# Start-up split by projection, style and variance sums moved to other PSUM banks, activations loaded unit by unit

A Trainium2 kernel in raw Bass, reviewed for correctness before it was run.

## The reference

~~~python
import numpy as np
import jax
import jax.numpy as jnp
def _softmax(x, axis=-1):
    return jax.nn.softmax(x, axis=axis)
def _gelu(x):
    return jax.nn.gelu(x, approximate=True)
def _silu(x):
    return jax.nn.silu(x)
def _sigmoid(x):
    return jax.nn.sigmoid(x)
def _layernorm(x, axis=-1, eps=1e-05):
    m = jnp.mean(x, axis=axis, keepdims=True)
    v = jnp.var(x, axis=axis, keepdims=True)
    return (x - m) / jnp.sqrt(v + eps)
def _scatter_add(tgt, idx, src, axis=0):
    return tgt.at[idx].add(src)
def _segment_sum(src, seg, n):
    return jax.ops.segment_sum(src, seg, n)
kernel_name = 'mk_cond_resid_d1_seqx_r4_bcbf13'
def setup_inputs(seed: int=0):
    np.random.seed(seed)
    _w = jnp.asarray
    def _rec_inputs():
        import jax
        import jax.numpy as jnp
        _rk = jax.random.key(seed)
        x = 7.22e-05 + 1 * jax.random.normal(jax.random.fold_in(_rk, 1), (16, 256, 256), jnp.float32)
        _lenS = 256 - jax.random.randint(jax.random.fold_in(_rk, 7), (16,), 0, max(1, 256 // 4) + 1, jnp.int32)
        _lenS2 = 256 - jax.random.randint(jax.random.fold_in(_rk, 8), (16,), 0, max(1, 256 // 4) + 1, jnp.int32)
        cond_512 = 0.0061147 + 1.02565 * jax.random.normal(jax.random.fold_in(_rk, 11), (16, 128), jnp.float32)
        return (x, cond_512)
    x, cond_512 = _rec_inputs()
    def _L0_cond_setup():
        import jax, jax.numpy as jnp
        import numpy as np
        import math
        HEAD_NUM = 16
        EPS = 1e-08
        def modulated_linear(x, s, aff_w, aff_b, w, b):
            style = s @ aff_w.T + aff_b
            w_mod = w[None, :, :] * style[:, None, :]
            demod = jax.lax.rsqrt(jnp.sum(w_mod * w_mod, axis=2) + EPS)
            w_mod = w_mod * demod[:, :, None]
            return jnp.einsum('bni,boi->bno', x, w_mod) + b
        key = jax.random.key(seed)
        ks = jax.random.split(key, 6)
        B, N, F, S = (8, 256, 256, 128)
        return {'x': jax.random.normal(ks[0], (B, N, F), dtype=jnp.float32), 's': jax.random.normal(ks[1], (B, S), dtype=jnp.float32), 'k_aff_w': jax.random.normal(ks[2], (F, S), dtype=jnp.float32) * 0.02, 'k_aff_b': jnp.ones((F,), dtype=jnp.float32), 'k_w': jax.random.normal(ks[3], (F, F), dtype=jnp.float32) * 0.02, 'k_b': jnp.zeros((F,), dtype=jnp.float32), 'o_aff_w': jax.random.normal(ks[4], (F, S), dtype=jnp.float32) * 0.02, 'o_aff_b': jnp.ones((F,), dtype=jnp.float32), 'o_w': jax.random.normal(ks[5], (F, F), dtype=jnp.float32) * 0.02, 'o_b': jnp.zeros((F,), dtype=jnp.float32)}
    _L0_cond_all = _L0_cond_setup()
    _L0_cond_in = {k: v for k, v in _L0_cond_all.items() if k in ('k_aff_w', 'k_aff_b', 'k_w', 'k_b', 'o_aff_w', 'o_aff_b', 'o_w', 'o_b')}
    del _L0_cond_all
    return {'x': x, 'cond_512': cond_512, 'L0_cond_k_aff_w': _L0_cond_in['k_aff_w'], 'L0_cond_k_aff_b': _L0_cond_in['k_aff_b'], 'L0_cond_k_w': _L0_cond_in['k_w'], 'L0_cond_k_b': _L0_cond_in['k_b'], 'L0_cond_o_aff_w': _L0_cond_in['o_aff_w'], 'L0_cond_o_aff_b': _L0_cond_in['o_aff_b'], 'L0_cond_o_w': _L0_cond_in['o_w'], 'L0_cond_o_b': _L0_cond_in['o_b']}
def reference(x, cond_512, L0_cond_k_aff_w, L0_cond_k_aff_b, L0_cond_k_w, L0_cond_k_b, L0_cond_o_aff_w, L0_cond_o_aff_b, L0_cond_o_w, L0_cond_o_b):
    import jax
    import jax.numpy as jnp
    def _L0_cond_ref(x, s, k_aff_w, k_aff_b, k_w, k_b, o_aff_w, o_aff_b, o_w, o_b):
        import jax, jax.numpy as jnp
        import numpy as np
        import math
        HEAD_NUM = 16
        EPS = 1e-08
        def modulated_linear(x, s, aff_w, aff_b, w, b):
            style = s @ aff_w.T + aff_b
            w_mod = w[None, :, :] * style[:, None, :]
            demod = jax.lax.rsqrt(jnp.sum(w_mod * w_mod, axis=2) + EPS)
            w_mod = w_mod * demod[:, :, None]
            return jnp.einsum('bni,boi->bno', x, w_mod) + b
        B, N, F = x.shape
        H = HEAD_NUM
        D = F // H
        kx = modulated_linear(x, s, k_aff_w, k_aff_b, k_w, k_b)
        kx = kx.reshape(B, N, H, D)
        q = k = v = kx
        scores = jnp.einsum('bnhd,bnjd->bnhj', q, k) / math.sqrt(D)
        A = jax.nn.softmax(scores, axis=-1)
        out = jnp.einsum('bnhj,bnjd->bnhd', A, v).reshape(B, N, F)
        out = modulated_linear(out, s, o_aff_w, o_aff_b, o_w, o_b)
        return out
    x = x + _L0_cond_ref(x, cond_512, L0_cond_k_aff_w, L0_cond_k_aff_b, L0_cond_k_w, L0_cond_k_b, L0_cond_o_aff_w, L0_cond_o_aff_b, L0_cond_o_w, L0_cond_o_b)
    return x
_drawn_inputs = setup_inputs
def setup_inputs(seed=0):
    import zlib
    import numpy as np
    out = dict(_drawn_inputs(seed))
    spreads = {'L0_cond_k_aff_b': (1.0, 0.2),
     'L0_cond_k_b': (0.0, 0.1),
     'L0_cond_o_aff_b': (1.0, 0.2),
     'L0_cond_o_b': (0.0, 0.1)}
    factors = {}
    for name, (base, spread) in spreads.items():
        noise = np.random.default_rng([zlib.crc32(name.encode()), seed]).standard_normal(out[name].shape)
        drawn = base * np.exp(spread * noise) if base else spread * noise
        out[name] = jnp.asarray(drawn.astype(out[name].dtype))
    for name, factor in factors.items():
        out[name] = (out[name] * factor).astype(out[name].dtype)
    return out
~~~

## The kernel before

This version passed the check below.

~~~python
from contextlib import ExitStack
import concourse.bass as bass
from concourse import mybir
BATCH, SEQ, FEAT, COND, HEADS = 16, 256, 256, 128, 16
DIM = FEAT // HEADS
P = 128
UNIT = 512
UNITS = BATCH * SEQ // UNIT
HALF_UNIT = UNIT // 2
BPU = UNIT // SEQ
CH = FEAT // P
PACK = P // DIM
OCTETS = UNIT // PACK
TILES = OCTETS // PACK
HT = TILES // 2
GROUPS = 4
STRIP = 32
PAD = DIM
DE = DIM + 1
EARLY = 4
AHEAD = 3
PEEL = 2
EPS = 1e-8
SCALE = 1.0 / float(DIM) ** 0.5
ACT_TERMS = 4
def wait_positive(engine, semaphore, value):
    if not isinstance(value, int) or value > 0:
        engine.wait_ge(semaphore, value)
def build(nc, x, params, weights, y):
    fp32 = mybir.dt.float32
    ALU = mybir.AluOpType
    ACT = mybir.ActivationFunctionType
    AX = mybir.AxisListType
    k_scratch = nc.dram_tensor("k_scratch", (UNITS, PACK, FEAT, OCTETS), fp32, kind="Internal").ap()
    o_scratch = nc.dram_tensor("o_scratch", (UNITS, PACK, FEAT, OCTETS), fp32, kind="Internal").ap()
    ctx = ExitStack()
    with ctx:
        def sb(name, shape):
            return ctx.enter_context(nc.sbuf_tensor(name, shape, fp32))
        def pb(name, shape):
            return ctx.enter_context(nc.psum_tensor(name, shape, fp32))
        def sem(name):
            return ctx.enter_context(nc.semaphore(name))
        par = sb("par", [P, params.shape[1]])
        affine = par[:, 0:2 * FEAT].rearrange("c (m i) -> c m i", m=2)
        cond = par[:, 2 * FEAT:2 * FEAT + BATCH]
        at = 2 * FEAT + BATCH
        affine_bias = par[:, at:at + 4].rearrange("p (m c) -> p m c", m=2)
        out_bias = par[:, at + 4:at + 8].rearrange("p (m c) -> p m c", m=2)
        block_mask = par[:, at + 8:at + 8 + PACK]
        ident = par[:, at + 8 + PACK:at + 8 + PACK + P]
        wT = sb("wT", [P, 2, CH, FEAT])
        w_sq = sb("w_sq", [P, 2, CH, FEAT])
        style = sb("style", [P, 2, CH, BATCH])
        style_sq = sb("style_sq", [P, 2, CH, BATCH])
        var = sb("var", [P, 2, CH, BATCH])
        root = sb("root", [P, 2, CH, BATCH])
        inv0 = sb("inv0", [P, 2, CH, BATCH])
        newton = sb("newton", [P, 2, CH, BATCH])
        newton2 = sb("newton2", [P, 2, CH, BATCH])
        demod = sb("demod", [P, 2, CH, BATCH])
        xT = sb("xT", [P, UNITS, CH, UNIT])
        xs = sb("xs", [P, CH, UNIT])
        kT = sb("kT", [P, CH, UNIT])
        k_sd = sb("k_sd", [P, HEADS, OCTETS])
        k_sj = sb("k_sj", [P, DIM, OCTETS])
        k_stat = sb("k_stat", [P, PAD + OCTETS * STRIP])
        blocks1 = sb("blocks1", [P, PACK, OCTETS, HEADS])
        blocks2 = sb("blocks2", [P, PACK, OCTETS, DE])
        row_max = sb("row_max", [P, 2, HT, PACK])
        attn = sb("attn", [P, 2, HT, PACK, HEADS])
        k_sjc = sb("k_sjc", [P, OCTETS, DIM])
        a_stat = sb("a_stat", [P, PAD + OCTETS * STRIP])
        inv_sum = sb("inv_sum", [P, GROUPS, 2, PACK])
        mixed = sb("mixed", [P, DIM, PACK, TILES])
        oT = sb("oT", [P, CH, UNIT])
        os_ = sb("os", [P, CH, UNIT])
        yT = sb("yT", [P, CH, UNIT])
        proj = [pb(f"proj{c}", [P, UNIT]) for c in range(CH)]
        score = [pb(f"score{h}", [P, HT, PACK, HEADS]) for h in range(2)]
        turned = [pb(f"turned{h}", [P, HT, PACK, HEADS]) for h in range(2)]
        mix = [pb(f"mix{g}", [P, 2, PACK, DE]) for g in range(2)]
        k_cols = k_stat[:, PAD:].rearrange("p (n w) -> p n w", w=STRIP)[:, :, 0:HEADS]
        a_cols = a_stat[:, PAD:].rearrange("p (n w) -> p n w", w=STRIP)[:, :, 0:HEADS]
        params_loaded, weights_loaded = sem("params_loaded"), sem("weights_loaded")
        x_loaded = [sem(f"x_loaded{u}") for u in range(EARLY)]
        x_rest_loaded = sem("x_rest_loaded")
        style_summed, style_ready, style_squared = sem("style_summed"), sem("style_ready"), sem("style_squared")
        w_squared, var_summed, var_ready = sem("w_squared"), sem("var_summed"), sem("var_ready")
        root_ready, demod_step, demod_ready = sem("root_ready"), sem("demod_step"), sem("demod_ready")
        pads_zeroed, blocks_zeroed, ones_set = sem("pads_zeroed"), sem("blocks_zeroed"), sem("ones_set")
        xs_ready = sem("xs_ready")
        k_projected = [sem(f"k_projected{c}") for c in range(CH)]
        k_evacuated = [sem(f"k_evacuated{c}") for c in range(CH)]
        k_stored = [sem(f"k_stored{c}") for c in range(CH)]
        k_sd_loaded, k_sj_loaded = sem("k_sd_loaded"), sem("k_sj_loaded")
        k_stat_ready, blocks1_ready = sem("k_stat_ready"), sem("blocks1_ready")
        k_sj_copied = sem("k_sj_copied")
        blocks2_act, blocks2_pool = sem("blocks2_act"), sem("blocks2_pool")
        scored, max_ready, centered, exp_ready = sem("scored"), sem("max_ready"), sem("centered"), sem("exp_ready")
        attn_turned, a_stat_ready = sem("attn_turned"), sem("a_stat_ready")
        mix_done, inv_ready, mix_divided = sem("mix_done"), sem("inv_ready"), sem("mix_divided")
        o_stored, oT_loaded, os_ready = sem("o_stored"), sem("oT_loaded"), sem("os_ready")
        y_projected = [sem(f"y_projected{c}") for c in range(CH)]
        y_evacuated = [sem(f"y_evacuated{c}") for c in range(CH)]
        y_added = [sem(f"y_added{c}") for c in range(CH)]
        y_stored = [sem(f"y_stored{c}") for c in range(CH)]
        block = ctx.enter_context(nc.Block())
        @block.sync
        def _(sp):
            sp.dma_start(par[:], params).then_inc(params_loaded, 16)
            for m in range(2):
                sp.dma_start(wT[:, m], weights[m].rearrange("(c p) o -> p c o", p=P)).then_inc(weights_loaded, 16)
            def counts(u):
                values = (u, u + 1, 2 * u, GROUPS * (u + 1), 16 * (u + 1))
                return values if isinstance(u, int) else tuple(sp.snap(sp.to_reg(v)) for v in values)
            def load_x(u):
                sp.dma_start(xT[:, u], x[u].rearrange("c p t -> p c t")).then_inc(x_loaded[u], 16)
            def load_sd(u):
                u, _, halves, _, dmas = counts(u)
                for c in range(CH):
                    sp.wait_ge(k_stored[c], dmas)
                wait_positive(sp, k_stat_ready, halves)
                for s in range(PACK):
                    sp.dma_start(k_sd[DIM * s:DIM * (s + 1)],
                                 k_scratch[u, s].rearrange("(h d) n -> d h n", d=DIM)).then_inc(k_sd_loaded, 16)
            def load_sj(u):
                u, _, halves, _, dmas = counts(u)
                for c in range(CH):
                    sp.wait_ge(k_stored[c], dmas)
                wait_positive(sp, k_sj_copied, u)
                sp.dma_start(k_sj[:].rearrange("p d n -> p (d n)"),
                             k_scratch[u].rearrange("s (j d) n -> (s j) (d n)", d=DIM)).then_inc(k_sj_loaded, 16)
            def turn_o(u):
                u, _, _, groups, dmas = counts(u)
                sp.wait_ge(mix_divided, groups)
                sp.dma_start(o_scratch[u].rearrange("v (h d) n -> (v h) (d n)", d=DIM),
                             mixed[:].rearrange("p d s t -> p (d s t)")).then_inc(o_stored, 16)
                sp.wait_ge(o_stored, dmas)
                wait_positive(sp, os_ready, u)
                for c in range(CH):
                    sp.dma_start(oT[:, c, :].rearrange("p (v n) -> p v n", v=PACK),
                                 o_scratch[u, :, c * P:(c + 1) * P, :].rearrange("v p n -> p v n")
                                 ).then_inc(oT_loaded, 16)
            def store_y(u):
                u, next_u, _, _, _ = counts(u)
                for c in range(CH):
                    sp.wait_ge(y_added[c], next_u)
                    sp.dma_start(y[u, c], yT[:, c, :]).then_inc(y_stored[c], 16)
            for u in range(EARLY - 1):
                load_x(u)
            load_sd(0)
            load_sj(0)
            load_x(EARLY - 1)
            load_sd(1)
            sp.dma_start(xT[:, EARLY:UNITS].rearrange("p u c t -> p (u c) t"),
                         x[EARLY:UNITS].rearrange("u c p t -> p (u c) t")).then_inc(x_rest_loaded, 16)
            load_sj(1)
            load_sd(2)
            def unit(u, sd=True, sj=True):
                turn_o(u - 1)
                if sj:
                    load_sj(u + 1)
                if not isinstance(u, int) or u > 1:
                    store_y(u - 2)
                if sd:
                    load_sd(u + 2)
            for u in range(1, PEEL):
                unit(u)
            with sp.Fori(PEEL, UNITS - 2) as u:
                unit(u)
            unit(UNITS - 2, sd=False)
            unit(UNITS - 1, sd=False, sj=False)
            turn_o(UNITS - 1)
            store_y(UNITS - 2)
            store_y(UNITS - 1)
            for c in range(CH):
                sp.wait_ge(y_stored[c], 16 * UNITS)
        @block.tensor
        def _(pe):
            pe.wait_ge(params_loaded, 16)
            for m in range(2):
                for c in range(CH):
                    q = (m * CH + c) * BATCH
                    last = pe.matmul(proj[0][:, q:q + BATCH], affine[:, m, c * P:(c + 1) * P], cond,
                                     start=True, stop=True)
            last.then_inc(style_summed, 1)
            pe.wait_ge(style_squared, 1)
            pe.wait_ge(w_squared, 1)
            for m in range(2):
                for c in range(CH):
                    q = (m * CH + c) * BATCH
                    for i in range(CH):
                        last = pe.matmul(proj[1][:, q:q + BATCH], w_sq[:, m, i, c * P:(c + 1) * P],
                                         style_sq[:, m, i, :], start=(i == 0), stop=(i == CH - 1))
            last.then_inc(var_summed, 1)
            def project(u, c):
                pe.wait_ge(xs_ready, u + 1)
                for i in range(CH):
                    last = pe.matmul(proj[c][:], wT[:, 0, i, c * P:(c + 1) * P], xs[:, i, :],
                                     start=(i == 0), stop=(i == CH - 1))
                last.then_inc(k_projected[c], 1)
            def finish(u, c):
                pe.wait_ge(os_ready, u + 1)
                for i in range(CH):
                    last = pe.matmul(proj[c][:], wT[:, 1, i, c * P:(c + 1) * P], os_[:, i, :],
                                     start=(i == 0), stop=(i == CH - 1))
                last.then_inc(y_projected[c], 1)
            def scores(u, h):
                pe.wait_ge(k_stat_ready, 2 * u + h + 1)
                pe.wait_ge(blocks1_ready, 2 * u + h + 1)
                wait_positive(pe, centered, 2 * u + h - 1)
                for t in range(HT):
                    for half in range(2):
                        for strip in range(4):
                            n = (h * HT + t) * PACK + 2 * strip + half
                            col = PAD + n * STRIP - half * PAD
                            last = pe.matmul(score[h][STRIP * strip:STRIP * (strip + 1), t], k_stat[:, col:col + STRIP],
                                             blocks1[:, :, n, :], start=(half == 0), stop=(half == 1))
                last.then_inc(scored, 1)
            def turn(u, h):
                pe.wait_ge(exp_ready, 2 * u + h + 1)
                wait_positive(pe, a_stat_ready, 2 * u + h - 1)
                for t in range(HT):
                    last = pe.transpose(turned[h][:, t].rearrange("p s h -> p (s h)"),
                                        attn[:, h, t].rearrange("p s j -> p (s j)"), ident)
                last.then_inc(attn_turned, 1)
            def mix_values(u, h):
                pe.wait_ge(a_stat_ready, 2 * u + h + 1)
                pe.wait_ge(blocks2_act, 2 * u + h + 1)
                pe.wait_ge(blocks2_pool, 2 * u + h + 1)
                for k in range(2):
                    g = 2 * h + k
                    wait_positive(pe, mix_divided, GROUPS * u + g - 1)
                    for t in range(2):
                        for half in range(2):
                            for strip in range(4):
                                n = (2 * g + t) * PACK + 2 * strip + half
                                col = PAD + n * STRIP - half * PAD
                                last = pe.matmul(mix[g % 2][STRIP * strip:STRIP * (strip + 1), t], a_stat[:, col:col + STRIP],
                                                 blocks2[:, :, n, :], start=(half == 0), stop=(half == 1))
                    last.then_inc(mix_done, 1)
            pe.wait_ge(style_ready, 4)
            pe.wait_ge(var_ready, 1)
            for u in range(AHEAD):
                for c in range(CH):
                    wait_positive(pe, k_evacuated[c], u)
                    project(u, c)
            def unit(u, ahead=True):
                behind = not isinstance(u, int) or u > 0
                scores(u, 0)
                scores(u, 1)
                for c in range(CH):
                    if ahead:
                        pe.wait_ge(k_evacuated[c], u + AHEAD)
                        wait_positive(pe, y_evacuated[c], u - 1)
                        project(u + AHEAD, c)
                    turn(u, c)
                mix_values(u, 0)
                mix_values(u, 1)
                if behind:
                    for c in range(CH):
                        pe.wait_ge(k_evacuated[c], u + AHEAD + 1 if ahead else UNITS)
                        wait_positive(pe, y_evacuated[c], u - 1)
                        finish(u - 1, c)
            for u in range(PEEL):
                unit(u)
            with pe.Fori(PEEL, UNITS - AHEAD) as u:
                unit(u)
            for u in range(UNITS - AHEAD, UNITS):
                unit(u, ahead=False)
            for c in range(CH):
                pe.wait_ge(y_evacuated[c], UNITS - 1)
                finish(UNITS - 1, c)
        @block.vector
        def _(dve):
            dve.memset(k_stat[:], 0.0).then_inc(pads_zeroed, 1)
            dve.wait_ge(style_summed, 1)
            for m in range(2):
                for c in range(CH):
                    q = (m * CH + c) * BATCH
                    dve.tensor_scalar(style[:, m, c, :], proj[0][:, q:q + BATCH], affine_bias[:, m, c:c + 1], None,
                                      ALU.add).then_inc(style_ready, 1)
            dve.wait_ge(style_ready, 4)
            dve.tensor_tensor(style_sq[:], style[:], style[:], ALU.mult).then_inc(style_squared, 1)
            def scale_x(u):
                for c in range(CH):
                    wait_positive(dve, k_projected[c], u)
                early = isinstance(u, int) and u < EARLY
                dve.wait_ge(x_loaded[u] if early else x_rest_loaded, 16)
                for i in range(CH):
                    for b in range(BPU):
                        last = dve.tensor_scalar(xs[:, i, b * SEQ:(b + 1) * SEQ], xT[:, u, i, b * SEQ:(b + 1) * SEQ],
                                                 style[:, 0, i, bass.ds(BPU * u + b, 1)], None, ALU.mult)
                last.then_inc(xs_ready, 1)
            scale_x(0)
            dve.wait_ge(var_summed, 1)
            dve.tensor_scalar(var[:].rearrange("p m c b -> p (m c b)"), proj[1][:, 0:2 * CH * BATCH], EPS, None,
                              ALU.add).then_inc(var_ready, 1)
            dve.wait_ge(root_ready, 1)
            dve.reciprocal(inv0[:], root[:]).then_inc(demod_step, 1)
            dve.wait_ge(demod_step, 1)
            dve.tensor_tensor(newton[:], inv0[:], inv0[:], ALU.mult).then_inc(demod_step, 1)
            dve.wait_ge(demod_step, 2)
            dve.tensor_tensor(newton2[:], newton[:], var[:], ALU.mult).then_inc(demod_step, 1)
            dve.wait_ge(demod_step, 3)
            dve.tensor_scalar(newton[:], newton2[:], -0.5, 1.5, ALU.mult, ALU.add).then_inc(demod_step, 1)
            dve.wait_ge(demod_step, 4)
            dve.tensor_tensor(demod[:], newton[:], inv0[:], ALU.mult).then_inc(demod_ready, 1)
            def spread_stat(u, h):
                dve.wait_ge(k_sd_loaded, PACK * 16 * (u + 1))
                wait_positive(dve, scored, 2 * u + h - 1)
                n0 = h * OCTETS // 2
                dve.tensor_copy(k_cols[:, n0:n0 + OCTETS // 2, :],
                                 k_sd[:, :, n0:n0 + OCTETS // 2].rearrange("p h n -> p n h")).then_inc(k_stat_ready, 1)
            def spread1(u, h):
                dve.wait_ge(k_stat_ready, 2 * u + h + 1)
                wait_positive(dve, scored, 2 * u + h - 1)
                n0 = h * OCTETS // 2
                for s in range(PACK):
                    last = dve.tensor_scalar(blocks1[:, s, n0:n0 + OCTETS // 2, :], k_cols[:, n0:n0 + OCTETS // 2, :],
                                             block_mask[:, s:s + 1], None, ALU.mult)
                last.then_inc(blocks1_ready, 1)
            def center(u, h):
                dve.wait_ge(scored, 2 * u + h + 1)
                dve.tensor_reduce(row_max[:, h], score[h][:], AX.X, ALU.max).then_inc(max_ready, 1)
                dve.wait_ge(max_ready, 2 * u + h + 1)
                wait_positive(dve, attn_turned, 2 * u + h - 1)
                dve.tensor_tensor(attn[:, h].rearrange("p t s j -> p (t s) j"), score[h][:].rearrange("p t s j -> p (t s) j"),
                                  row_max[:, h].rearrange("p t s -> p (t s)").unsqueeze(2).to_broadcast([P, HT * PACK, HEADS]),
                                  ALU.subtract).then_inc(centered, 1)
            def divide(u, g):
                dve.wait_ge(mix_done, GROUPS * u + g + 1)
                dve.reciprocal(inv_sum[:, g], mix[g % 2][:, :, :, DIM]).then_inc(inv_ready, 1)
                dve.wait_ge(inv_ready, GROUPS * u + g + 1)
                if g == 0:
                    wait_positive(dve, o_stored, 16 * u)
                dve.tensor_tensor(mixed[:, :, :, 2 * g:2 * g + 2].rearrange("p d s t -> p t s d"),
                                  mix[g % 2][:, :, :, 0:DIM],
                                  inv_sum[:, g].unsqueeze(3).to_broadcast([P, 2, PACK, DIM]),
                                  ALU.mult).then_inc(mix_divided, 1)
            def scale_o(u):
                dve.wait_ge(oT_loaded, CH * 16 * (u + 1))
                for c in range(CH):
                    wait_positive(dve, y_projected[c], u)
                for i in range(CH):
                    for b in range(BPU):
                        dst = os_[:, i, :].rearrange("p (v r) -> p v r", v=PACK)[:, :, b * OCTETS // 2:(b + 1) * OCTETS // 2]
                        src = oT[:, i, :].rearrange("p (v r) -> p v r", v=PACK)[:, :, b * OCTETS // 2:(b + 1) * OCTETS // 2]
                        last = dve.tensor_scalar(dst, src, style[:, 1, i, bass.ds(BPU * u + b, 1)], None, ALU.mult)
                last.then_inc(os_ready, 1)
            for u in range(1, AHEAD):
                scale_x(u)
            dve.wait_ge(blocks_zeroed, 1)
            for h in range(2):
                spread_stat(0, h)
                spread1(0, h)
            scale_x(AHEAD)
            def unit(u, ahead=True, spread=True):
                center(u, 0)
                center(u, 1)
                if spread:
                    spread_stat(u + 1, 0)
                    spread1(u + 1, 0)
                divide(u, 0)
                divide(u, 1)
                if not isinstance(u, int) or u > 0:
                    scale_o(u - 1)
                divide(u, 2)
                divide(u, 3)
                if spread:
                    spread_stat(u + 1, 1)
                    spread1(u + 1, 1)
                if ahead:
                    scale_x(u + AHEAD + 1)
            for u in range(PEEL):
                unit(u)
            with dve.Fori(PEEL, UNITS - AHEAD - 1) as u:
                unit(u)
            for u in range(UNITS - AHEAD - 1, UNITS):
                unit(u, ahead=False, spread=u < UNITS - 1)
            scale_o(UNITS - 1)
        @block.gpsimd
        def _(pool):
            pool.memset(blocks1[:], 0.0).then_inc(blocks_zeroed, 1)
            pool.memset(blocks2[:], 0.0).then_inc(blocks_zeroed, 1)
            pool.memset(a_stat[:], 0.0).then_inc(pads_zeroed, 1)
            pool.wait_ge(params_loaded, 16)
            pool.wait_ge(blocks_zeroed, 2)
            pool.wait_ge(pads_zeroed, 2)
            for s in range(PACK):
                pool.tensor_copy(blocks2[:, s, :, DIM], block_mask[:, s:s + 1].to_broadcast([P, OCTETS])
                                 ).then_inc(ones_set, 1)
            def spread2(u, h):
                pool.wait_ge(k_sj_copied, u + 1)
                wait_positive(pool, mix_done, GROUPS * u + 2 * h - 2)
                n0 = h * OCTETS // 2
                for s in range(ACT_TERMS, PACK):
                    last = pool.tensor_tensor(blocks2[:, s, n0:n0 + OCTETS // 2, 0:DIM],
                                              k_sjc[:, n0:n0 + OCTETS // 2, :],
                                              block_mask[:, s:s + 1].unsqueeze(2).to_broadcast([P, OCTETS // 2, DIM]),
                                              ALU.mult)
                last.then_inc(blocks2_pool, 1)
            def add_x(u):
                for c in range(CH):
                    pool.wait_ge(y_evacuated[c], u + 1)
                    y_view = yT[:, c, :].rearrange("p (v r) -> p v r", v=PACK)
                    pool.tensor_tensor(y_view, y_view, xT[:, u, c, :].rearrange("p (r v) -> p v r", v=PACK),
                                       ALU.add).then_inc(y_added[c], 1)
            for h in range(2):
                spread2(0, h)
            def unit(u, ahead, behind):
                if ahead:
                    spread2(u + 1, 0)
                    spread2(u + 1, 1)
                if behind:
                    add_x(u - 1)
            for u in range(PEEL):
                unit(u, True, u > 0)
            with pool.Fori(PEEL, UNITS - 1) as u:
                unit(u, True, True)
            unit(UNITS - 1, False, True)
            add_x(UNITS - 1)
        @block.scalar
        def _(act):
            act.wait_ge(weights_loaded, 32)
            act.activation(w_sq[:], wT[:], ACT.Square).then_inc(w_squared, 1)
            act.wait_ge(var_ready, 1)
            act.activation(root[:], var[:], ACT.Sqrt).then_inc(root_ready, 1)
            act.wait_ge(demod_ready, 1)
            def evacuate_k(u, c):
                act.wait_ge(k_projected[c], u + 1)
                wait_positive(act, k_stored[c], 16 * u)
                for b in range(BPU):
                    q = BPU * u + b
                    last = act.activation(kT[:, c, b * SEQ:(b + 1) * SEQ], proj[c][:, b * SEQ:(b + 1) * SEQ], ACT.Identity,
                                          bias=out_bias[:, 0, c:c + 1], scale=demod[:, 0, c, bass.ds(q, 1)])
                last.then_inc(k_evacuated[c], 1)
            def exponent(u, h):
                act.wait_ge(centered, 2 * u + h + 1)
                act.activation(attn[:, h], attn[:, h], ACT.Exp, scale=SCALE).then_inc(exp_ready, 1)
            def copy_turned(u, h):
                act.wait_ge(attn_turned, 2 * u + h + 1)
                wait_positive(act, mix_done, GROUPS * u + 2 * h - 2)
                n0 = h * OCTETS // 2
                act.activation(a_cols[:, n0:n0 + OCTETS // 2, :], turned[h][:].rearrange("p t v h -> p (t v) h"),
                               ACT.Copy).then_inc(a_stat_ready, 1)
            def copy_sj(u):
                act.wait_ge(k_sj_loaded, 16 * (u + 1))
                wait_positive(act, blocks2_act, 2 * u)
                wait_positive(act, blocks2_pool, 2 * u)
                act.activation(k_sjc[:], k_sj[:].rearrange("p d n -> p n d"), ACT.Copy).then_inc(k_sj_copied, 1)
            def store_k(u, c):
                act.wait_ge(k_evacuated[c], u + 1)
                act.dma_start(k_scratch[u, :, c * P:(c + 1) * P, :].rearrange("s p n -> p s n"),
                              kT[:, c, :].rearrange("p (s n) -> p s n", s=PACK)).then_inc(k_stored[c], 16)
            def spread2(u, h):
                act.wait_ge(k_sj_copied, u + 1)
                wait_positive(act, mix_done, GROUPS * u + 2 * h - 2)
                n0 = h * OCTETS // 2
                for s in range(ACT_TERMS):
                    last = act.activation(blocks2[:, s, n0:n0 + OCTETS // 2, 0:DIM],
                                          k_sjc[:, n0:n0 + OCTETS // 2, :],
                                          ACT.Copy, scale=block_mask[:, s:s + 1])
                last.then_inc(blocks2_act, 1)
            def evacuate_y(u, c):
                act.wait_ge(y_projected[c], u + 1)
                wait_positive(act, y_stored[c], 16 * u)
                for b in range(BPU):
                    q = BPU * u + b
                    half = slice(b * OCTETS // 2, (b + 1) * OCTETS // 2)
                    last = act.activation(yT[:, c, :].rearrange("p (v r) -> p v r", v=PACK)[:, :, half],
                                          proj[c][:].rearrange("p (v r) -> p v r", v=PACK)[:, :, half], ACT.Identity,
                                          bias=out_bias[:, 1, c:c + 1], scale=demod[:, 1, c, bass.ds(q, 1)])
                last.then_inc(y_evacuated[c], 1)
            for u in range(AHEAD):
                for c in range(CH):
                    evacuate_k(u, c)
                for c in range(CH):
                    store_k(u, c)
            act.wait_ge(pads_zeroed, 2)
            act.wait_ge(ones_set, PACK)
            copy_sj(0)
            for h in range(2):
                spread2(0, h)
            def unit(u, ahead=True, spread=True):
                exponent(u, 0)
                exponent(u, 1)
                for c in range(CH):
                    if ahead:
                        evacuate_k(u + AHEAD, c)
                    copy_turned(u, c)
                if ahead:
                    for c in range(CH):
                        store_k(u + AHEAD, c)
                if spread:
                    copy_sj(u + 1)
                    spread2(u + 1, 0)
                    spread2(u + 1, 1)
                if not isinstance(u, int) or u > 0:
                    for c in range(CH):
                        evacuate_y(u - 1, c)
            for u in range(PEEL):
                unit(u)
            with act.Fori(PEEL, UNITS - AHEAD) as u:
                unit(u)
            for u in range(UNITS - AHEAD, UNITS):
                unit(u, ahead=False, spread=u < UNITS - 1)
            for c in range(CH):
                evacuate_y(UNITS - 1, c)
def kernel(x, cond_512, L0_cond_k_aff_w, L0_cond_k_aff_b, L0_cond_k_w, L0_cond_k_b,
           L0_cond_o_aff_w, L0_cond_o_aff_b, L0_cond_o_w, L0_cond_o_b):
    import numpy as np
    import concourse.bacc as bacc
    from concourse.bass_utils import run_bass_kernel_spmd
    fp32 = mybir.dt.float32
    x_in = np.ascontiguousarray(np.asarray(x).reshape(UNITS, UNIT, CH, P).transpose(0, 2, 3, 1))
    def column(v):
        return np.asarray(v).reshape(CH, P).T
    mask = np.repeat(np.eye(PACK, dtype=np.float32), DIM, axis=0)
    params = np.ascontiguousarray(np.concatenate([
        np.asarray(L0_cond_k_aff_w).T, np.asarray(L0_cond_o_aff_w).T, np.asarray(cond_512).T,
        column(L0_cond_k_aff_b), column(L0_cond_o_aff_b), column(L0_cond_k_b), column(L0_cond_o_b),
        mask, np.eye(P, dtype=np.float32)], axis=1))
    weights = np.ascontiguousarray(np.stack([np.asarray(L0_cond_k_w).T, np.asarray(L0_cond_o_w).T]))
    nc = bacc.Bacc("TRN2", target_bir_lowering=False, num_devices=1)
    arrays = {"x_in": x_in, "params": params, "weights": weights}
    aps = [nc.dram_tensor(name, a.shape, fp32, kind="ExternalInput").ap() for name, a in arrays.items()]
    y = nc.dram_tensor("y", (UNITS, CH, P, UNIT), fp32, kind="ExternalOutput").ap()
    build(nc, *aps, y)
    result = run_bass_kernel_spmd(nc, [arrays], core_ids=[0])
    out = result.results[0]["y"].reshape(UNITS, FEAT, PACK, PACK, TILES)
    return np.ascontiguousarray(out.transpose(0, 3, 4, 2, 1)).reshape(BATCH, SEQ, FEAT)
~~~

## The change

The change shortens the start-up path so that the first K projection does not wait for parameters, weights and demodulation factors that only the output projection needs. Parameters and weights arrive in two parts each. The style, variance and Newton chain runs once per projection, with its sums placed in the `turned` banks so that `proj` is free at once. The single large load of the remaining activations becomes one load per unit inside the sync loop, and early K stores are paced so that the first reload of K gets through.

~~~diff
--- before.py
+++ after.py
@@ -16,9 +16,9 @@
 GROUPS = 4
 STRIP = 32
 PAD = DIM
 DE = DIM + 1
-EARLY = 4
+EARLY = 5
 AHEAD = 3
 PEEL = 2
 EPS = 1e-8
 SCALE = 1.0 / float(DIM) ** 0.5
@@ -40,16 +40,17 @@
         def pb(name, shape):
             return ctx.enter_context(nc.psum_tensor(name, shape, fp32))
         def sem(name):
             return ctx.enter_context(nc.semaphore(name))
+        head = FEAT + BATCH + 2 * 2 * CH + PACK
         par = sb("par", [P, params.shape[1]])
-        affine = par[:, 0:2 * FEAT].rearrange("c (m i) -> c m i", m=2)
-        cond = par[:, 2 * FEAT:2 * FEAT + BATCH]
-        at = 2 * FEAT + BATCH
+        affine = [par[:, 0:FEAT], par[:, head:head + FEAT]]
+        cond = par[:, FEAT:FEAT + BATCH]
+        at = FEAT + BATCH
         affine_bias = par[:, at:at + 4].rearrange("p (m c) -> p m c", m=2)
         out_bias = par[:, at + 4:at + 8].rearrange("p (m c) -> p m c", m=2)
-        block_mask = par[:, at + 8:at + 8 + PACK]
-        ident = par[:, at + 8 + PACK:at + 8 + PACK + P]
+        block_mask = par[:, at + 8:head]
+        ident = par[:, head + FEAT:head + FEAT + P]
         wT = sb("wT", [P, 2, CH, FEAT])
         w_sq = sb("w_sq", [P, 2, CH, FEAT])
         style = sb("style", [P, 2, CH, BATCH])
         style_sq = sb("style_sq", [P, 2, CH, BATCH])
@@ -79,11 +80,16 @@
         proj = [pb(f"proj{c}", [P, UNIT]) for c in range(CH)]
         score = [pb(f"score{h}", [P, HT, PACK, HEADS]) for h in range(2)]
         turned = [pb(f"turned{h}", [P, HT, PACK, HEADS]) for h in range(2)]
         mix = [pb(f"mix{g}", [P, 2, PACK, DE]) for g in range(2)]
+        style_sum = turned[0][:, 0].rearrange("p s h -> p (s h)")[:, 0:2 * CH * BATCH].rearrange(
+            "p (m c b) -> p m c b", m=2, c=CH)
+        var_sum = turned[1][:, 0].rearrange("p s h -> p (s h)")[:, 0:2 * CH * BATCH].rearrange(
+            "p (m c b) -> p m c b", m=2, c=CH)
         k_cols = k_stat[:, PAD:].rearrange("p (n w) -> p n w", w=STRIP)[:, :, 0:HEADS]
         a_cols = a_stat[:, PAD:].rearrange("p (n w) -> p n w", w=STRIP)[:, :, 0:HEADS]
-        params_loaded, weights_loaded = sem("params_loaded"), sem("weights_loaded")
+        params_loaded, ident_loaded = sem("params_loaded"), sem("ident_loaded")
+        weights_loaded = [sem(f"weights_loaded{m}") for m in range(2)]
         x_loaded = [sem(f"x_loaded{u}") for u in range(EARLY)]
         x_rest_loaded = sem("x_rest_loaded")
         style_summed, style_ready, style_squared = sem("style_summed"), sem("style_ready"), sem("style_squared")
         w_squared, var_summed, var_ready = sem("w_squared"), sem("var_summed"), sem("var_ready")
@@ -107,16 +113,23 @@
         y_stored = [sem(f"y_stored{c}") for c in range(CH)]
         block = ctx.enter_context(nc.Block())
         @block.sync
         def _(sp):
-            sp.dma_start(par[:], params).then_inc(params_loaded, 16)
-            for m in range(2):
-                sp.dma_start(wT[:, m], weights[m].rearrange("(c p) o -> p c o", p=P)).then_inc(weights_loaded, 16)
+            sp.dma_start(par[:, 0:head], params[:, 0:head]).then_inc(params_loaded, 16)
+            def load_w(m):
+                sp.dma_start(wT[:, m], weights[m].rearrange("(c p) o -> p c o", p=P)).then_inc(weights_loaded[m], 16)
             def counts(u):
                 values = (u, u + 1, 2 * u, GROUPS * (u + 1), 16 * (u + 1))
                 return values if isinstance(u, int) else tuple(sp.snap(sp.to_reg(v)) for v in values)
             def load_x(u):
-                sp.dma_start(xT[:, u], x[u].rearrange("c p t -> p c t")).then_inc(x_loaded[u], 16)
+                early = isinstance(u, int) and u < EARLY
+                if not early:
+                    wait_positive(sp, x_rest_loaded, 16 * (u - EARLY) if isinstance(u, int) else
+                                  sp.snap(sp.to_reg(16 * (u - EARLY))))
+                source = x[u] if isinstance(u, int) else x[bass.ds(u, 1)].rearrange("u c p t -> (u c) p t")
+                target = xT[:, u] if isinstance(u, int) else xT[:, bass.ds(u, 1)].rearrange("p u c t -> p (u c) t")
+                sp.dma_start(target, source.rearrange("c p t -> p c t")
+                             ).then_inc(x_loaded[u] if early else x_rest_loaded, 16)
             def load_sd(u):
                 u, _, halves, _, dmas = counts(u)
                 for c in range(CH):
                     sp.wait_ge(k_stored[c], dmas)
@@ -146,19 +159,24 @@
                 u, next_u, _, _, _ = counts(u)
                 for c in range(CH):
                     sp.wait_ge(y_added[c], next_u)
                     sp.dma_start(y[u, c], yT[:, c, :]).then_inc(y_stored[c], 16)
-            for u in range(EARLY - 1):
-                load_x(u)
+            load_w(0)
+            load_x(0)
+            sp.dma_start(par[:, head:], params[:, head:]).then_inc(ident_loaded, 16)
+            load_x(1)
+            load_w(1)
+            load_x(2)
             load_sd(0)
             load_sj(0)
-            load_x(EARLY - 1)
+            load_x(3)
             load_sd(1)
-            sp.dma_start(xT[:, EARLY:UNITS].rearrange("p u c t -> p (u c) t"),
-                         x[EARLY:UNITS].rearrange("u c p t -> p (u c) t")).then_inc(x_rest_loaded, 16)
             load_sj(1)
+            load_x(4)
             load_sd(2)
-            def unit(u, sd=True, sj=True):
+            def unit(u, load=True, sd=True, sj=True):
+                if load:
+                    load_x(u + AHEAD + 1)
                 turn_o(u - 1)
                 if sj:
                     load_sj(u + 1)
                 if not isinstance(u, int) or u > 1:
@@ -166,35 +184,31 @@
                 if sd:
                     load_sd(u + 2)
             for u in range(1, PEEL):
                 unit(u)
-            with sp.Fori(PEEL, UNITS - 2) as u:
-                unit(u)
-            unit(UNITS - 2, sd=False)
-            unit(UNITS - 1, sd=False, sj=False)
+            with sp.Fori(PEEL, UNITS - AHEAD - 1) as u:
+                unit(u)
+            for u in range(UNITS - AHEAD - 1, UNITS):
+                unit(u, load=False, sd=u + 2 < UNITS, sj=u + 1 < UNITS)
             turn_o(UNITS - 1)
             store_y(UNITS - 2)
             store_y(UNITS - 1)
             for c in range(CH):
                 sp.wait_ge(y_stored[c], 16 * UNITS)
         @block.tensor
         def _(pe):
-            pe.wait_ge(params_loaded, 16)
-            for m in range(2):
-                for c in range(CH):
-                    q = (m * CH + c) * BATCH
-                    last = pe.matmul(proj[0][:, q:q + BATCH], affine[:, m, c * P:(c + 1) * P], cond,
-                                     start=True, stop=True)
-            last.then_inc(style_summed, 1)
-            pe.wait_ge(style_squared, 1)
-            pe.wait_ge(w_squared, 1)
-            for m in range(2):
-                for c in range(CH):
-                    q = (m * CH + c) * BATCH
+            def sum_style(m):
+                for c in range(CH):
+                    last = pe.matmul(style_sum[:, m, c, :], affine[m][:, c * P:(c + 1) * P], cond, start=True, stop=True)
+                last.then_inc(style_summed, 1)
+            def sum_var(m):
+                pe.wait_ge(style_squared, m + 1)
+                pe.wait_ge(w_squared, m + 1)
+                for c in range(CH):
                     for i in range(CH):
-                        last = pe.matmul(proj[1][:, q:q + BATCH], w_sq[:, m, i, c * P:(c + 1) * P],
-                                         style_sq[:, m, i, :], start=(i == 0), stop=(i == CH - 1))
-            last.then_inc(var_summed, 1)
+                        last = pe.matmul(var_sum[:, m, c, :], w_sq[:, m, i, c * P:(c + 1) * P], style_sq[:, m, i, :],
+                                         start=(i == 0), stop=(i == CH - 1))
+                last.then_inc(var_summed, 1)
             def project(u, c):
                 pe.wait_ge(xs_ready, u + 1)
                 for i in range(CH):
                     last = pe.matmul(proj[c][:], wT[:, 0, i, c * P:(c + 1) * P], xs[:, i, :],
@@ -239,11 +253,19 @@
                                 col = PAD + n * STRIP - half * PAD
                                 last = pe.matmul(mix[g % 2][STRIP * strip:STRIP * (strip + 1), t], a_stat[:, col:col + STRIP],
                                                  blocks2[:, :, n, :], start=(half == 0), stop=(half == 1))
                     last.then_inc(mix_done, 1)
-            pe.wait_ge(style_ready, 4)
-            pe.wait_ge(var_ready, 1)
+            pe.wait_ge(params_loaded, 16)
+            sum_style(0)
+            pe.wait_ge(weights_loaded[0], 16)
+            sum_var(0)
             for u in range(AHEAD):
+                if u == 1:
+                    pe.wait_ge(ident_loaded, 16)
+                    sum_style(1)
+                if u == 2:
+                    pe.wait_ge(weights_loaded[1], 16)
+                    sum_var(1)
                 for c in range(CH):
                     wait_positive(pe, k_evacuated[c], u)
                     project(u, c)
             def unit(u, ahead=True):
@@ -274,40 +296,41 @@
                 finish(UNITS - 1, c)
         @block.vector
         def _(dve):
             dve.memset(k_stat[:], 0.0).then_inc(pads_zeroed, 1)
-            dve.wait_ge(style_summed, 1)
-            for m in range(2):
-                for c in range(CH):
-                    q = (m * CH + c) * BATCH
-                    dve.tensor_scalar(style[:, m, c, :], proj[0][:, q:q + BATCH], affine_bias[:, m, c:c + 1], None,
+            def styles(m):
+                dve.wait_ge(style_summed, m + 1)
+                for c in range(CH):
+                    dve.tensor_scalar(style[:, m, c, :], style_sum[:, m, c, :], affine_bias[:, m, c:c + 1], None,
                                       ALU.add).then_inc(style_ready, 1)
-            dve.wait_ge(style_ready, 4)
-            dve.tensor_tensor(style_sq[:], style[:], style[:], ALU.mult).then_inc(style_squared, 1)
+                dve.wait_ge(style_ready, CH * (m + 1))
+                dve.tensor_tensor(style_sq[:, m], style[:, m], style[:, m], ALU.mult).then_inc(style_squared, 1)
+            def square_w(m):
+                dve.wait_ge(weights_loaded[m], 16)
+                dve.tensor_tensor(w_sq[:, m], wT[:, m], wT[:, m], ALU.mult).then_inc(w_squared, 1)
+            def demodulation(m):
+                dve.wait_ge(var_summed, m + 1)
+                dve.tensor_scalar(var[:, m], var_sum[:, m], EPS, None, ALU.add).then_inc(var_ready, 1)
+                dve.wait_ge(root_ready, m + 1)
+                dve.reciprocal(inv0[:, m], root[:, m]).then_inc(demod_step, 1)
+                dve.wait_ge(demod_step, 4 * m + 1)
+                dve.tensor_tensor(newton[:, m], inv0[:, m], inv0[:, m], ALU.mult).then_inc(demod_step, 1)
+                dve.wait_ge(demod_step, 4 * m + 2)
+                dve.tensor_tensor(newton2[:, m], newton[:, m], var[:, m], ALU.mult).then_inc(demod_step, 1)
+                dve.wait_ge(demod_step, 4 * m + 3)
+                dve.tensor_scalar(newton[:, m], newton2[:, m], -0.5, 1.5, ALU.mult, ALU.add).then_inc(demod_step, 1)
+                dve.wait_ge(demod_step, 4 * m + 4)
+                dve.tensor_tensor(demod[:, m], newton[:, m], inv0[:, m], ALU.mult).then_inc(demod_ready, 1)
             def scale_x(u):
                 for c in range(CH):
                     wait_positive(dve, k_projected[c], u)
                 early = isinstance(u, int) and u < EARLY
-                dve.wait_ge(x_loaded[u] if early else x_rest_loaded, 16)
+                dve.wait_ge(x_loaded[u] if early else x_rest_loaded, 16 if early else 16 * (u - EARLY + 1))
                 for i in range(CH):
                     for b in range(BPU):
                         last = dve.tensor_scalar(xs[:, i, b * SEQ:(b + 1) * SEQ], xT[:, u, i, b * SEQ:(b + 1) * SEQ],
                                                  style[:, 0, i, bass.ds(BPU * u + b, 1)], None, ALU.mult)
                 last.then_inc(xs_ready, 1)
-            scale_x(0)
-            dve.wait_ge(var_summed, 1)
-            dve.tensor_scalar(var[:].rearrange("p m c b -> p (m c b)"), proj[1][:, 0:2 * CH * BATCH], EPS, None,
-                              ALU.add).then_inc(var_ready, 1)
-            dve.wait_ge(root_ready, 1)
-            dve.reciprocal(inv0[:], root[:]).then_inc(demod_step, 1)
-            dve.wait_ge(demod_step, 1)
-            dve.tensor_tensor(newton[:], inv0[:], inv0[:], ALU.mult).then_inc(demod_step, 1)
-            dve.wait_ge(demod_step, 2)
-            dve.tensor_tensor(newton2[:], newton[:], var[:], ALU.mult).then_inc(demod_step, 1)
-            dve.wait_ge(demod_step, 3)
-            dve.tensor_scalar(newton[:], newton2[:], -0.5, 1.5, ALU.mult, ALU.add).then_inc(demod_step, 1)
-            dve.wait_ge(demod_step, 4)
-            dve.tensor_tensor(demod[:], newton[:], inv0[:], ALU.mult).then_inc(demod_ready, 1)
             def spread_stat(u, h):
                 dve.wait_ge(k_sd_loaded, PACK * 16 * (u + 1))
                 wait_positive(dve, scored, 2 * u + h - 1)
                 n0 = h * OCTETS // 2
@@ -348,10 +371,17 @@
                         dst = os_[:, i, :].rearrange("p (v r) -> p v r", v=PACK)[:, :, b * OCTETS // 2:(b + 1) * OCTETS // 2]
                         src = oT[:, i, :].rearrange("p (v r) -> p v r", v=PACK)[:, :, b * OCTETS // 2:(b + 1) * OCTETS // 2]
                         last = dve.tensor_scalar(dst, src, style[:, 1, i, bass.ds(BPU * u + b, 1)], None, ALU.mult)
                 last.then_inc(os_ready, 1)
-            for u in range(1, AHEAD):
-                scale_x(u)
+            styles(0)
+            square_w(0)
+            scale_x(0)
+            demodulation(0)
+            scale_x(1)
+            styles(1)
+            square_w(1)
+            scale_x(2)
+            demodulation(1)
             dve.wait_ge(blocks_zeroed, 1)
             for h in range(2):
                 spread_stat(0, h)
                 spread1(0, h)
@@ -422,13 +452,12 @@
             unit(UNITS - 1, False, True)
             add_x(UNITS - 1)
         @block.scalar
         def _(act):
-            act.wait_ge(weights_loaded, 32)
-            act.activation(w_sq[:], wT[:], ACT.Square).then_inc(w_squared, 1)
-            act.wait_ge(var_ready, 1)
-            act.activation(root[:], var[:], ACT.Sqrt).then_inc(root_ready, 1)
-            act.wait_ge(demod_ready, 1)
+            def roots(m):
+                act.wait_ge(var_ready, m + 1)
+                act.activation(root[:, m], var[:, m], ACT.Sqrt).then_inc(root_ready, 1)
+                act.wait_ge(demod_ready, m + 1)
             def evacuate_k(u, c):
                 act.wait_ge(k_projected[c], u + 1)
                 wait_positive(act, k_stored[c], 16 * u)
                 for b in range(BPU):
@@ -472,13 +501,16 @@
                     last = act.activation(yT[:, c, :].rearrange("p (v r) -> p v r", v=PACK)[:, :, half],
                                           proj[c][:].rearrange("p (v r) -> p v r", v=PACK)[:, :, half], ACT.Identity,
                                           bias=out_bias[:, 1, c:c + 1], scale=demod[:, 1, c, bass.ds(q, 1)])
                 last.then_inc(y_evacuated[c], 1)
+            roots(0)
             for u in range(AHEAD):
                 for c in range(CH):
                     evacuate_k(u, c)
-                for c in range(CH):
+                    if u == 1 and c == 0:
+                        act.wait_ge(k_sd_loaded, PACK * 16)
                     store_k(u, c)
+            roots(1)
             act.wait_ge(pads_zeroed, 2)
             act.wait_ge(ones_set, PACK)
             copy_sj(0)
             for h in range(2):
@@ -518,11 +550,11 @@
     def column(v):
         return np.asarray(v).reshape(CH, P).T
     mask = np.repeat(np.eye(PACK, dtype=np.float32), DIM, axis=0)
     params = np.ascontiguousarray(np.concatenate([
-        np.asarray(L0_cond_k_aff_w).T, np.asarray(L0_cond_o_aff_w).T, np.asarray(cond_512).T,
+        np.asarray(L0_cond_k_aff_w).T, np.asarray(cond_512).T,
         column(L0_cond_k_aff_b), column(L0_cond_o_aff_b), column(L0_cond_k_b), column(L0_cond_o_b),
-        mask, np.eye(P, dtype=np.float32)], axis=1))
+        mask, np.asarray(L0_cond_o_aff_w).T, np.eye(P, dtype=np.float32)], axis=1))
     weights = np.ascontiguousarray(np.stack([np.asarray(L0_cond_k_w).T, np.asarray(L0_cond_o_w).T]))
     nc = bacc.Bacc("TRN2", target_bir_lowering=False, num_devices=1)
     arrays = {"x_in": x_in, "params": params, "weights": weights}
     aps = [nc.dram_tensor(name, a.shape, fp32, kind="ExternalInput").ap() for name, a in arrays.items()]
~~~

## The check

The check is the build for the chip, then a run in the instruction-level simulator with its race detector on. The run must end, and the outputs must be finite and agree with the reference within bounds. The ways it can end:

A. it passes
B. a data race: two accesses to the same memory (SBUF, PSUM or DRAM) that nothing orders, a PSUM bank conflict among them
C. a semaphore race: a wait that different increments can meet, or an increment or clear that is not ordered with a wait and can change what the wait sees
D. deadlock or hang: instructions wait on each other for ever, whether the build finds the cycle, the simulator stops, or the run times out
E. NaN or inf turns up in an output or on the way
F. wrong values: finite, but they differ from the reference by more than the check allows
G. a read of memory that was never written or still holds another tile's data, or an access out of bounds
H. the build refuses the kernel: no space, an operand or instruction that the hardware rules do not allow, or a check of the builder such as low-precision accumulation
I. the chip stops the program with an error

## The review, before the run

**PSUM reuse.** This is the riskiest edit. `style_sum` sits in the bank of `turned[0]` and `var_sum` in that of `turned[1]`.
- `sum_style(1)` writes the bank that `styles(0)` reads. PE has already passed `pe.wait_ge(style_squared, m + 1)` in `sum_var(0)`. DVE gives that increment only after `dve.wait_ge(style_ready, CH * (m + 1))`, so its reads are finished.
- `sum_var(1)` needs `style_squared` at 2. That comes from `styles(1)`, which follows `demodulation(0)` on DVE, and `demodulation(0)` waits for `root_ready`. The read of `var_sum[:, 0]` is therefore over.
- The first `turn(0, h)` needs `exp_ready`, hence `centered`, hence DVE past `demodulation(1)`.
- The Trainium skill's PSUM page says a starting matmul clears written bits over the bank, not data. Each accumulation pair finishes before the next one starts, so finished sums survive. The old code packed `proj[0]` the same way.

**Start-up cycle check.**
- DVE runs `styles(0)`, `square_w(0)`, `scale_x(0)`, `demodulation(0)`, `scale_x(1)`, `styles(1)`, `square_w(1)`, `scale_x(2)`, `demodulation(1)`.
- PE runs style 0, variance 0, project 0, style 1, project 1, variance 1, project 2.
- ACT runs `roots(0)`, the evacuations of units 0 to 2, then `roots(1)`.
- `scale_x(2)` needs project 1, which needs evacuation 0 and `demod_ready` at 1; all come earlier.
- `demodulation(1)` needs `roots(1)`, behind evacuation 2, which needs project 2, `xs_ready` at 3 and `sum_var(1)`. DVE has supplied all of these by then.

**New ACT wait.** `act.wait_ge(k_sd_loaded, PACK * 16)` asks for 128, exactly the eight DMAs of `load_sd(0)`. Those need only `k_stored` at 16 on both chunks, issued for unit 0 before this wait. `load_sd(1)` needs `k_stored` at 32, which follows the wait, so no later increment can meet it.

**Activation loads.**
- Units 0 to 4 have their own semaphores.
- Unit 5 is loaded in `unit(1)`; `sp.Fori(2, 4)` loads units 6 and 7. The sync waits on `x_rest_loaded` are none, 16, 32. DVE waits `16 * (u - EARLY + 1)`: 16, 32, 48.
- Each load is issued after the previous one has fully landed, so 16 cannot be made of partial counts from two DMAs.
- Each `xT` slice is written once. `add_x` reaches it through `y_evacuated`, back to `scale_o` and the earlier `scale_x`.

**Sync loop.** The tail covers units 4 to 7, with `load_sd` up to 7 and `load_sj` up to 7, as before. `load_x(4)` precedes `load_sd(2)`, so DVE's `scale_x(4)` is not starved.

**Counts.** `demod_step` gives four increments per projection, against waits of 1 to 4 and 5 to 8. `style_ready` gives 2 and 4. `demod_ready` 1 covers `demod[:, 0]`, and 2 is met before any `evacuate_y`.

**Parameter layout.** `head` is 256+16+8+8 = 288. The bias columns are 272 to 279, the mask 280 to 287, the second affine 288 to 543, the identity 544 to 671. The host concatenation has the same order and width, 672. PE waits for `ident_loaded` before using `affine[1]` or `ident`. Pool's mask lies in the first part, under `params_loaded`.

**Weights.** PE and DVE wait on the right entry of `weights_loaded`. `w_sq` is now a DVE product with the same values.

**kT reuse.** `evacuate_k` still waits for `k_stored[c]` at `16 * u`; interleaving the stores by chunk is safe.

**Least trusted place.** `xT[:, bass.ds(u, 1)]` as a DMA destination is new: a register-held SBUF offset, with the DRAM side dynamic too. Its shapes agree at [128, 2, 512], and the size-1 axis folds legally. The index reaches only 7 of 8. Dynamic DRAM DMAs and dynamic SBUF engine reads already worked here, and the Trainium skill's DMA page gives the SBUF base a DGE table entry. A builder refusal is possible but unlikely.

Chances: A 0.87, B 0.03, C 0.02, D 0.02, E 0.005, F 0.01, G 0.01, H 0.03, I 0.005.

Forecast: A

## The result

The version passed the check.

## Why

The check passed. What follows is what holds up the parts of the change most likely to break; no run with a part left out is shown, so every slip named below is not run.

**Sums in the `turned` banks.** The eight PSUM tensors leave no bank free, so the sums must share a bank with one of them. Splitting by projection puts the second sums among the K projections, where `proj` is in use.
- `sum_style(1)` writes into the bank that `styles(0)` read. `pe.wait_ge(style_squared, m + 1)` in `sum_var(0)` comes earlier on PE. DVE gives that increment after `dve.wait_ge(style_ready, CH * (m + 1))`.
- `sum_var(1)` waits for `style_squared` at 2. DVE reaches it after `demodulation(0)`, whose wait on `root_ready` follows the read of `var_sum[:, 0]`.
- The first `turn` needs `exp_ready`, hence `centered`, hence DVE past `demodulation(1)`.

With the sums left in `proj` and the old waits on `style_ready` and `var_ready` dropped, `project` could have written a bank that DVE was still reading.

**Written bits.** `sum_var` runs both `i` terms for one `c` before the next. Had the two pairs been interleaved, the second start would have cleared the first pair's bits and lost a term.

**Activation loads.** `x_rest_loaded` now serves three DMAs, for units 5, 6 and 7. SP issues the first with no wait on it and waits for 16 and 32 before the other two, and DVE waits for 16, 32 and 48 through `16 * (u - EARLY + 1)`. Only one load is therefore in flight on that semaphore. Left at 16, DVE's wait would by itself have covered only the load of unit 5, not the slice that `scale_x(6)` reads. With SP's wait, partial increments of two DMAs cannot meet one wait.

**Sync loop bounds.** `sp.Fori(PEEL, UNITS - AHEAD - 1)` covers trips 2 and 3, which load units 6 and 7. The old end, `UNITS - 2`, would have had trip 4 load unit 8, outside `x` and `xT`. The tail conditions `sd=u + 2 < UNITS` and `sj=u + 1 < UNITS` still give the loads of K for units up to 7.

**Pacing wait on ACT.** In code order ACT stores both chunks of unit 0, then evacuates chunk 0 of unit 1, then meets `act.wait_ge(k_sd_loaded, PACK * 16)`. SP's `load_sd(0)` needs only those two stores and gives 8 × 16 = 128. `load_sd(1)` needs both `k_stored` at 32, behind the wait, and `k_stat_ready` at 2, so it cannot add to the count early. The same wait ahead of `store_k(0, 1)` would have hung: SP would wait for that store, and ACT for SP.

**Two chains through one engine order.** `roots(1)` stands after the evacuations of unit 2, and `demodulation(1)` after `scale_x(2)`. Evacuating unit 2 needs project 2, which needs `xs_ready` at 3 and comes after `sum_var(1)` on PE. The DVE work that all of that needs stands ahead of `demodulation(1)`. With `demodulation(1)` ahead of `scale_x(2)` on DVE, ACT would wait for project 2 and DVE for `root_ready`.

**Layout.** `head` is 288, and the host order of columns matches the slices, ending at 672.

The pass does not show whether the start-up became shorter, nor how near the output is to the bounds.

## On a chip

The simulator's pass leaves open how the DMA into `xT[:, bass.ds(u, 1)]` behaves on hardware; the Trainium skill's SBUF page says a start address held in a register is not checked by the ISA assert or the compiler back end, though here the offset is a whole number of fp32 elements by the code. Nothing shown measures the time saved or runs on a chip.

## The review in hindsight

The forecast was right. The step that decided it was walking PE, DVE and ACT through the start-up together: it listed the three orders side by side and checked that `demodulation(1)`, `roots(1)` and `sum_var(1)` never wait for something behind themselves. The second was counting `x_rest_loaded` on both sides, none, 16, 32 against 16, 32, 48, which closed both the data race and the shared-semaphore doubt.

For the pacing wait it gave only `k_stored` at 32 as the reason why `load_sd(1)` cannot add to `k_sd_loaded`. That is enough, but the line `wait_positive(sp, k_stat_ready, halves)` closes it a second time.

Its least trusted place, the register-held DMA destination, rested on likeness to other dynamic accesses and on the SBUF base having a DGE table entry, not on a rule that allows the form, and it gave a builder refusal a small chance. The build accepted it.

## What to carry to other kernels

When a start-up is split into stages, write the order of each engine side by side and check that no stage waits for work placed behind it on another engine. When a borrowed PSUM bank holds short-lived sums, find for each later write the wait that proves the last read is over. When one load becomes several on one semaphore, recount the waits on both sides, and do not leave two DMAs that are waited for separately in flight on one semaphore, since partial increments of both can meet the first one's wait.
